# A change to a kernel

A Trainium2 kernel in raw Bass. Each change is traced through the code before it is run; then its result is given, and at the end why.

## The inputs

The reference program's inputs, by name, type and shape:

~~~text
x: float32 [6250, 128]
src: int32 [100000]
dst: int32 [100000]
L0_gnn_W: float32 [128, 128]
L0_gnn_att_src: float32 [8, 16]
L0_gnn_att_dst: float32 [8, 16]
L0_gnn_bias: float32 [128]
L0_gnn_bn_gamma: float32 [128]
L0_gnn_bn_beta: float32 [128]
L1_gnn_W: float32 [128, 128]
L1_gnn_b: float32 [128]
L1_gnn_gamma: float32 [128]
L1_gnn_beta: float32 [128]
L2_gnn_W_pre: float32 [256, 128]
L2_gnn_b_pre: float32 [128]
L2_gnn_W_post: float32 [1664, 128]
L2_gnn_b_post: float32 [128]
L2_gnn_W_lin: float32 [128, 128]
L2_gnn_b_lin: float32 [128]
L2_gnn_gamma: float32 [128]
L2_gnn_beta: float32 [128]
L3_gnn_W_l: float32 [128, 128]
L3_gnn_b_l: float32 [128]
L3_gnn_W_r: float32 [128, 128]
L3_gnn_b_r: float32 [128]
L3_gnn_att: float32 [128]
L3_gnn_bias: float32 [128]
~~~

## The kernel

This version passes the check below. Parts that the changes do not touch are left out, as marked.

~~~python
import concourse.bass as bass
from concourse import mybir
from contextlib import ExitStack
import math
F32, I32, BF16 = mybir.dt.float32, mybir.dt.int32, mybir.dt.bfloat16
ALU, ACT, AX = mybir.AluOpType, mybir.ActivationFunctionType, mybir.AxisListType
P = 128
D = 128
N = 6250
E = 100000
TILES = -(-N // P)
LAST = N - (TILES - 1) * P
CHUNKS = -(-E // P)
FULL = E // P
TAIL = E - FULL * P
GROUP = 8
GROUPS = -(-(CHUNKS + TILES - 1) // GROUP)
STEPS = GROUPS * GROUP
IT = -(-(STEPS + GROUP) // P)
SPAD = IT * P
SLOTS = GROUP * P
BIG = 1e38
HEADS, HF = 8, 16
LN_EPS = BN_EPS = STD_EPS = 1e-5
SOFTMAX_EPS = 1e-16
SLOPE = 0.2
AVG_LOG = math.log(17.0)
SRC_ROWS = 125
SRC_COLS = E // SRC_ROWS
PICKS = -(-CHUNKS // GROUP)
PICKED = PICKS * GROUP
RING = 16
COUNTED = GROUP
# ... lines 34 to 39 stand in the diff
PNA_AHEAD = 2
def whole_program_tensors(nc, ctx):
    g = {"retired": None}
    def sb(name, shape, dt):
        g[name] = ctx.enter_context(nc.sbuf_tensor(name, shape, dt))
    g["gathered"] = [ctx.enter_context(nc.semaphore(f"gathered{b}")) for b in range(4)]
    g["rows_gathered"] = [16 * IT, 0, 0, 0]
    g["picked"] = [ctx.enter_context(nc.semaphore(f"picked{r}")) for r in range(4)]
    sb("eye", [P, P], F32)
    sb("iota_row", [P, P], F32)
    sb("iota_col", [P, 1], F32)
    sb("ones", [P, P], F32)
    sb("mhalf", [P, P], F32)
    sb("loc", [P, SPAD], F32)
    sb("src_idx", [P, SPAD], I32)
    sb("chunk_src", [P, PICKED], I32)
    sb("rows", [65, SPAD], I32)
    g["tile_row"], g["slot_row"] = g["rows"][0:1, :], g["rows"][32:33, :]
    g["batch_row"] = g["rows"][64:65, 0:GROUPS]
    sb("rs_out", [P, TILES], F32)
    sb("cnt", [P, TILES], F32)
    sb("X", [P, TILES, D], F32)
    sb("end_idx", [P, TILES], I32)
    sb("norms", [P, 6], F32)
    sb("W0", [D, D + 2 * HEADS], F32)
    sb("b0", [D, 1], F32)
    sb("W1", [D, D], F32)
    sb("b1", [D, 1], F32)
    sb("W2", [D, 2 * D], F32)
    sb("b_pre", [P, D], F32)
    sb("WF", [P, PNA_PARTS, D], F32)
    sb("b_fused", [D, 1], F32)
    sb("W3", [D, 2 * D + 1], F32)
    sb("b3", [P, 2 * D + 1], F32)
    sb("att", [D, 1], F32)
    sb("bias3", [P, D], F32)
    for name, shape, dt in (
        ("step_rows", (CHUNKS + 2, 2 * P), I32),
        ("keys", (P + SPAD * P + P,), F32),
        ("row_loc", (SPAD * P,), BF16),
        ("row_start", (SPAD * P,), BF16),
        ("row_end", (SPAD * P,), BF16),
        ("row_first", (SPAD * P,), BF16),
        ("tab0", (TILES * P, D + HEADS), F32),
        ("tab1", (TILES * P, D), F32),
        ("tab2", (TILES * P, D), F32),
        ("tab3", (TILES * P, D + 1), F32),
        ("own2", (TILES * P, D), F32),
        ("ht2", (P, TILES * P), F32),
        ("ends2", ((STEPS + 1) * P, 2 * D), F32),
    ):
        g[name] = nc.dram_tensor("dr_" + name, shape, dt, kind="Internal").ap()
    return g
def wait(eng, sem, value):
    if isinstance(value, int) and value <= 0:
        return
    eng.wait_ge(sem, value)
def wait_alone(eng, sem, value, stood):
    if isinstance(value, int) and value <= 0:
        return
    eng.wait_ge(sem, value)
    if not isinstance(value, int):
        eng.sem_inc(stood, 1)
def in_groups_of_two(eng, body):
    for k in range(GROUPS):
        body(k, k // 2, k % 2)
def in_groups_of_four(eng, body):
    for k in range(GROUPS):
        body(k, k // 4, k % 4)
def is_first(k):
    return isinstance(k, int) and k == 0
def is_last(k):
    return isinstance(k, int) and k == GROUPS - 1
def load_tiles(nc, engine, row, lo, n, top=TILES - 1):
    _, vals = nc.values_load_multi_w_load_instructions(
        row[0:1, bass.ds(lo, n)], engines=[engine], min_val=0, max_val=top,
        skip_runtime_bounds_check_because="the row is clamped to the last tile when it is built")
    return vals
def load_slots(nc, engine, g, lo):
    _, vals = nc.values_load_multi_w_load_instructions(
        g["slot_row"][:, bass.ds(lo, GROUP)], engines=[engine], min_val=0, max_val=RING * GROUP - 1,
        skip_runtime_bounds_check_because="the row holds the low bits of the chunks' numbers")
    return vals
def load_batches(nc, engine, g, k):
    _, vals = nc.values_load_multi_w_load_instructions(
        g["batch_row"][:, bass.ds(k, 1)], engines=[engine], min_val=1, max_val=PICKS)
# ... lines 126 to 141 left out
def build_steps(nc, g, x, src, dst, w, H0, XPA, lo_f, hi_f):
    with ExitStack() as ctx:
        def sb(name, shape, dt):
            return ctx.enter_context(nc.sbuf_tensor(name, shape, dt))
        sem = Semaphores(nc, g, "")
# ... lines 147 to 152 left out
        last_dst = sb("last_dst", [P, IT], I32)
        tail = sb("tail", [3, 2 * P], I32)
        fin = sb("fin", [P, IT], F32)
        big = sb("big", [P, IT], F32)
        itmp = sb("itmp", [P, IT], I32)
        iota_p = sb("iota_p", [P, IT], F32)
        iota_s = sb("iota_s", [P, SPAD], F32)
        ints = sb("ints", [P, SPAD], I32)
        intp = sb("intp", [P, IT], I32)
        before = sb("before", [P, IT, SPAD], BF16)
# ... lines 163 to 165 left out
        chunk_i = sb("chunk_i", [P, IT], I32)
        tile_c = sb("tile_c", [P, IT], F32)
        edges = sb("edges", [P, IT, 2 * P], I32)
# ... lines 169 to 182 left out
        by_chunk = sb("by_chunk", [P, IT, P], I32)
        by_chunk_f = sb("by_chunk_f", [P, IT, P], F32)
        slots = sb("slots", [33, SPAD], I32)
        ready = sb("ready", [65, GROUPS], I32)
        raw = sb("raw", [SRC_ROWS, SRC_COLS], I32)
# ... lines 188 to 209 left out
        weight_loads = [
            (g["WF"][:], w["L2_gnn_W_post"].rearrange("(k p) d -> p k d", p=P)),
            (g["b0"][:], w["L0_gnn_bias"].unsqueeze(1)),
            (g["W1"][:], w["L1_gnn_W"]), (g["b1"][:], w["L1_gnn_b"].unsqueeze(1)),
# ... lines 214 to 218 left out
            (g["att"][:], w["L3_gnn_att"].unsqueeze(1)), (g["bias3"][:], w["L3_gnn_bias"].partition_broadcast(P)),
        ] + [(g["norms"][:, i:i + 1], w[name].unsqueeze(1)) for i, name in enumerate((
# ... lines 221 to 272 left out
        with nc.Block() as block:
            @block.gpsimd
            def _(pool):
# ... lines 276 to 300 left out
                for k in range(IT):
                    pool.indirect_dma_start(
                        out=edges[:, k, :], out_offset=None, in_=g["step_rows"][:, :],
                        in_offset=bass.IndirectOffsetOnAxis(ap=chunk_i[:, k:k + 1], axis=0)).then_inc(gathered, 16)
# ... lines 305 to 307 left out
            def _(sp):
                clear_retired(g, sp)
                sp.dma_start(raw[:], src.rearrange("(p c) -> p c", p=SRC_ROWS)).then_inc(raw_in, 16)
                sp.dma_start(g["step_rows"][0:FULL, 0:P],
                             src[0:FULL * P].rearrange("(c e) -> c e", e=P)).then_inc(copied, 16)
# ... lines 313 to 315 left out
                sp.dma_start(tail[0:1, 0:TAIL], src[FULL * P:E].unsqueeze(0)).then_inc(tail_in, 16)
                sp.dma_start(tail[0:1, P:P + TAIL], dst[FULL * P:E].unsqueeze(0)).then_inc(tail_in, 16)
# ... lines 318 to 324 left out
                sp.dma_start(last_dst[FULL - whole * P:CHUNKS - whole * P, whole:whole + 1],
                             dst[E - 1:E].unsqueeze(0)).then_inc(last_in, 16)
# ... lines 327 to 330 left out
                sp.dma_start(g["X"][0:LAST, TILES - 1, :], x[whole_tiles:N, :]).then_inc(x_in[4], 16)
                sp.dma_start(by_chunk[:, 0:whole, :], src[0:whole * P * P].rearrange("(k p e) -> p k e", p=P, e=P)).then_inc(by_chunk_in, 16)
                sp.dma_start(by_chunk[0:FULL - whole * P, whole, :],
                             src[whole * P * P:FULL * P].rearrange("(p e) -> p e", e=P)).then_inc(by_chunk_in, 16)
                sp.dma_start(by_chunk[FULL - whole * P:CHUNKS - whole * P, whole, 0:TAIL], src[FULL * P:E].unsqueeze(0)).then_inc(by_chunk_in, 16)
# ... lines 336 to 340 left out
                sp.dma_start(g["keys"][0:P].unsqueeze(0), padrow[:]).then_inc(keys_out, 16)
                sp.dma_start(g["keys"][P + SPAD * P:2 * P + SPAD * P].unsqueeze(0), padrow[:]).then_inc(keys_out, 16)
# ... lines 343 to 345 left out
                table = g["tab0"].rearrange("(t p) d -> p t d", p=P)
                def store_row(row, tile):
                    sp.dma_start(g[row].rearrange("(k p e) -> p k e", p=P, e=P), tile[:]).then_inc(rows_out, 16)
                for j in range(NCN):
                    sp.wait_ge(n_xpa, j + 1)
                    sp.dma_start(table[:, own_tiles(j), :], XPA[:, own_tiles(j), 0:D + HEADS]).then_inc(tab_out, 16)
# ... lines 352 to 395 left out
            def _(dve):
# ... lines 397 to 472 left out
                for h, width in enumerate((HALF // GROUP, GROUPS - HALF // GROUP)):
# ... lines 474 to 478 left out
                V.tensor_single_scalar(g["slot_row"], slots[32:33, :], RING * GROUP - 1, op=ALU.bitwise_and).then_inc(readied, 1)
# ... lines 480 to 486 left out
                V_tile = tile_c[:].unsqueeze(2).to_broadcast([P, IT, P])
# ... lines 488 to 517 left out
                V.tensor_tensor(v[:], v[:], carried_own[:].unsqueeze(2).to_broadcast([P, IT, P]), ALU.mult).then_inc(first_step, 1)
# ... lines 519 to 533 left out
            def _(pe):
# ... lines 535 to 566 left out
                def turn_edges(k):
                    wait(pe, edges_taken, k - 1)
                    for j, m in enumerate((locp[:, k, :], ef[:, k, 0:P], by_chunk_f[:, k, :])):
# ... lines 570 to 591 left out
def per_feature(v, tiles=TILES):
    return v.unsqueeze(1).to_broadcast([P, tiles, v.shape[1]])
class ResidualNorm:
    def __init__(self, nc, g, ctx, name, norm, ch, products, rows_ring, residual=True):
# ... lines 596 to 598 left out
        def sb(n, shape, dt=F32):
            return ctx.enter_context(nc.sbuf_tensor(name + n, shape, dt))
        self.sem = sem = Semaphores(nc, g, name)
# ... lines 602 to 650 left out
    def column_stats(self, dve, j):
        lo = j * self.ch * P
        dve.wait_ge(self.ut_in, j + 1)
        self.nc.vector.bn_stats(self.cs[:, j, :], self.UT[:, lo:min(N, lo + self.ch * P)]).then_inc(self.col_stats, 1)
# ... lines 655 to 736 left out
class Count:
    def __init__(self, eng, sem, before):
        self.eng, self.sem, self.n = eng, sem, before
    def then(self, ins):
        ins.then_inc(self.sem, 1)
        self.n = self.n + 1
        self.eng.wait_ge(self.sem, self.n)
def gather_step(g, pool, table, out, step, gathered):
    pool.indirect_dma_start(out=out, out_offset=None, in_=table,
                            in_offset=bass.IndirectOffsetOnAxis(ap=g["src_idx"][:, step:step + 1], axis=0)).then_inc(gathered, 16)
def onehot_rows(nodes, loc, k):
    return (nodes[:].unsqueeze(1).to_broadcast([P, GROUP, P]),
            loc[:, bass.ds(k * GROUP, GROUP)].unsqueeze(2).to_broadcast([P, GROUP, P]))
def gat_pass(nc, g, table, XPA, ACC, lo_f, hi_f):
    heads, hd, AC = HEADS, HF, ACC.shape[2]
    own_slope, destination = XPA[:, :, D:D + heads], XPA[:, :, D + heads:D + 2 * heads]
    WC = D + heads
    ROWS = GROUP * heads
    CHANGES = GROUP + 2
    with ExitStack() as ctx:
        def sb(n, shape, dt=F32):
            return ctx.enter_context(nc.sbuf_tensor("e_" + n, shape, dt))
        def ps(n, shape):
            return ctx.enter_context(nc.psum_tensor("e_" + n, shape, F32))
        sem = Semaphores(nc, g, "e_")
        G = sb("G", [P, 4, GROUP, WC])
# ... lines 763 to 802 left out
        before, beyond = ET[0:ROWS, 192:193], ET[0:ROWS, 200:201]
# ... lines 804 to 847 left out
        mm_done = sem("mm_done")
# ... lines 849 to 856 left out
        with nc.Block() as block:
            @block.gpsimd
            def _(pool):
                for k in range(GROUPS):
                    b = k % 4
                    for s in range(GROUP):
# ... lines 863 to 879 left out
                        gather_step(g, pool, table[:, :], G[:, b, s, 0:WC], k * GROUP + s, gathered[b])
# ... lines 881 to 885 left out
            def _(sp):
                clear_retired(g, sp)
                def body(k, i, b):
                    c = b % 2
                    wait(sp, st_done, k - 1)
                    sp.dma_start(LR[:, c, :], g["row_loc"][bass.ds(k * SLOTS, SLOTS)].partition_broadcast(P)).then_inc(locrow_in[c], 16)
                    if is_first(k):
                        for j, row in enumerate(("row_first", "row_end")):
# ... lines 894 to 896 left out
                    for t, row in ((MS, "row_start"), (ME, "row_end"), (MF, "row_first")):
                        steps = g[row][bass.ds(k * SLOTS, SLOTS)].rearrange("(s e) -> s e", e=P)
# ... lines 899 to 901 left out
            def _(act):
# ... lines 903 to 910 left out
                def squares(k, b, steps):
                    if steps[0] == 0:
                        nc.scalar.copy(LOC[:, b, :], g["loc"][:, bass.ds(k * GROUP, GROUP)]).then_inc(loc_in, 1)
# ... lines 914 to 926 left out
                def whole_steps(k, b):
                    wait_alone(act, beyond_done, k - 1, stood)
                    nc.scalar.copy(passed[:, b % 2].rearrange("o d (h s) -> o d h s", h=heads),
                                   whole[:, bass.ds(k, 1)].rearrange("o k d s -> o (k d) s").unsqueeze(2).to_broadcast([1, 2, heads, GROUP])
                                   ).then_inc(passed_in, 1)
                def onehots(k, b):
                    wait_alone(act, apart_done, 2 * k + 2, stood)
                    wait_alone(act, mm_done, GROUP * (k - 1), stood)
# ... lines 935 to 953 left out
            def _(dve):
# ... lines 955 to 958 left out
                V.tensor_copy(iota_rep[:], g["iota_row"][0:SRC_ROWS, :].unsqueeze(2).to_broadcast([SRC_ROWS, P, COUNTED])).then_inc(numbered, 1)
# ... lines 960 to 981 left out
                def edge_scores(k, i, b):
# ... lines 983 to 986 left out
                    V.tensor_tensor(Z[:], G[:, b, :, D:WC], Z[:], ALU.add).then_inc(summed, 1)
# ... lines 988 to 998 left out
                def over_steps(k, b):
# ... lines 1000 to 1007 left out
                    V.scalar_tensor_tensor(row_f[:, :, 0], from_f[:, :, GROUP - 1], last_of[:, bass.ds(k, 1)], ends_last,
# ... lines 1009 to 1019 left out
                def differences(k, b):
# ... lines 1021 to 1023 left out
                    V.tensor_tensor(RH[:, p, :, WC:AC], stab.rearrange("p h s -> p s h"),
                                    has[:, bass.ds(k * GROUP, GROUP)].unsqueeze(2).to_broadcast([P, GROUP, heads]), ALU.mult)
                def weighted_rows(k, b, parts):
                    if parts[0] == 0:
                        dve.wait_ge(p_done, k + 1)
                    for part in parts:
                        steps = slice(part * GROUP // 4, (part + 1) * GROUP // 4)
                        V.tensor_tensor(RH[:, b % 2, steps, 0:D].rearrange("p s (h f) -> p s h f", h=heads),
                                        G[:, b, steps, 0:D].rearrange("p s (h f) -> p s h f", h=heads),
                                        weight[:, steps, :].unsqueeze(3).to_broadcast([P, GROUP // 4, heads, hd]),
                                        ALU.mult).then_inc(rh_done, 1)
                def factors_of_nodes(k):
                    dve.wait_ge(factors_done, k + 1)
                    V.tensor_scalar(R[:], factors, others[:, bass.ds(k, 1)], None, ALU.max).then_inc(r_done, 1)
                def tiles_of(k):
                    return load_tiles(nc, mybir.EngineType.DVE, g["tile_row"], k * GROUP, GROUP)
                def rescale(k, tiles):
                    dve.wait_ge(r_done, k + 1)
                    dve.wait_ge(acc_done, CHANGES * k + 1)
                    for cols in (slice(0, D), slice(D, WC)):
                        rows = ACC[:, bass.ds(tiles[0], 1), cols].rearrange("p o (h f) -> p (o h) f", h=heads)
                        V.tensor_tensor(rows, rows, R[:].unsqueeze(2).to_broadcast([P, heads, rows.shape[2]]),
                                        ALU.mult).then_inc(acc_done, 1)
                def add(k, tiles, steps):
                    for s in steps:
                        dst = ACC[:, bass.ds(tiles[s], 1), :].rearrange("p o c -> p (o c)")
                        if s % 3 == 0:
                            dve.wait_ge(mm_done, GROUP * k + min(s + 3, GROUP))
                        dve.wait_ge(acc_done, CHANGES * k + 3 + s)
                        V.tensor_tensor(dst, dst, OUT[:, s // 3, (s % 3) * AC:(s % 3 + 1) * AC], ALU.add).then_inc(acc_done, 1)
                def sources_apart(k):
                    wait(dve, counted, k)
                    cols = bass.ds(k * COUNTED, COUNTED)
                    V.tensor_tensor(eq_lo[:], iota_rep[:], lo_f[:, cols].unsqueeze(1).to_broadcast([SRC_ROWS, P, COUNTED]), ALU.is_equal)
                    V.tensor_tensor(eq_hi[:], iota_rep[:, 0:TILES, :], hi_f[:, cols].unsqueeze(1).to_broadcast([SRC_ROWS, TILES, COUNTED]),
# ... lines 1059 to 1091 left out
            def _(pe):
                def tiles_of(k):
                    return load_tiles(nc, mybir.EngineType.PE, g["tile_row"], k * GROUP, GROUP)
                def destinations(k, b, tiles):
                    pe.wait_ge(st_done, k + 1)
                    wait(pe, summed, 2 * k - 1 if not is_first(k) else 0)
                    for s, t in enumerate(tiles):
                        ins = nc.tensor.matmul(dp[:, s], ST[:, b % 2, s * P:(s + 1) * P],
                                               split[:, bass.ds(t, 1)].rearrange("p o c h -> p (o c h)"), start=True, stop=True)
# ... lines 1101 to 1121 left out
                def sums(k, b, steps):
                    if steps[0] == 0:
                        pe.wait_ge(s_done, k + 1)
                    for s in steps:
# ... lines 1126 to 1129 left out
                        nc.tensor.matmul(OUT[:, s // 3, (s % 3) * AC:(s % 3 + 1) * AC], S[:, b % 2, s, :], RH[:, b % 2, s, :],
                                         start=True, stop=True).then_inc(mm_done, 1)
# ... lines 1132 to 1172 left out
def gatv2_pass(nc, g, table, minus_xr, ACC, att):
    AC = D + 1
    HALF = GROUP // 2
    with ExitStack() as ctx:
        def sb(n, shape, dt=F32):
            return ctx.enter_context(nc.sbuf_tensor("v_" + n, shape, dt))
        sem = Semaphores(nc, g, "v_")
        G = sb("G", [P, 4, GROUP, AC + 1])
        XR = sb("XR", [P, TILES, 3, D], BF16)
# ... lines 1182 to 1208 left out
        NODES = ctx.enter_context(nc.psum_tensor("v_NODES", [P, 512], F32))
        ROWS = ctx.enter_context(nc.psum_tensor("v_ROWS", [P, 512], F32))
        nodes = NODES[:, 0:P]
        weights, factors = NX[:, 0:GROUP], NX[:, GROUP:2 * GROUP]
        scores, columns = ROWS[0:GROUP, 0:P], ROWS[:, P:P + GROUP]
        last_row, before = ROWS[0:1, 160:160 + GROUP], ROWS[0:GROUP, 192:193]
# ... lines 1215 to 1251 left out
        mm_done = sem("mm_done")
# ... lines 1253 to 1257 left out
        with nc.Block() as block:
            @block.gpsimd
            def _(pool):
                pool.memset(G[:, :, :, 0:1], 1.0).then_inc(start, 1)
                for k in range(GROUPS):
                    b = k % 4
                    for s in range(GROUP):
# ... lines 1265 to 1281 left out
                        gather_step(g, pool, table[:, :], G[:, b, s, 1:AC + 1], k * GROUP + s, gathered[b])
            @block.sync
            def _(sp):
# ... lines 1285 to 1291 left out
                def body(k, i, b):
                    c = b % 2
                    wait(sp, st_done, k - 1)
                    sp.dma_start(LR[:, c, :], g["row_loc"][bass.ds(k * SLOTS, SLOTS)].partition_broadcast(P)).then_inc(locrow_in[c], 16)
                    wait(sp, drop_done, k - 1)
                    for t, row in ((MS, "row_start"), (ME, "row_end"), (MF, "row_first")):
                        sp.dma_start(t[:, c, :], g[row][bass.ds(k * SLOTS, SLOTS)].rearrange("(s e) -> s e", e=P)).then_inc(masks_in[c], 16)
# ... lines 1299 to 1302 left out
            def _(act):
# ... lines 1304 to 1329 left out
                def weighted_rows(k, b):
# ... lines 1331 to 1334 left out
                    for s in range(GROUP):
                        wait_alone(act, mm_done, GROUP * (k - 1) + s + 1, stood)
                        nc.scalar.activation(RH[:, s, :], G[:, b, s, 0:AC], ACT.Copy, scale=PW[:, s:s + 1]).then_inc(rh_done, 1)
# ... lines 1338 to 1353 left out
            def _(dve):
                V = nc.vector
                V.memset(state[:, 0:1], -BIG).then_inc(start, 1)
                V.tensor_copy(nodes, g["iota_row"][:]).then_inc(start, 1)
# ... lines 1358 to 1390 left out
                def onehots(k, b):
                    wait(dve, mm_done, GROUP * (k - 1))
                    V.tensor_tensor(S[:, b % 2], *onehot_rows(nodes, g["loc"], k), ALU.is_equal).then_inc(s_done, 1)
                def over_steps(k, i, b):
# ... lines 1395 to 1401 left out
                    V.tensor_tensor_scan(out=state[:, lo + 1:lo + 1 + GROUP], data0=whole[:, bass.ds(k * GROUP, GROUP)], data1=last_row,
# ... lines 1403 to 1411 left out
                def columns_out(k, b):
                    dve.wait_ge(columns_done, k + 1)
                    V.tensor_tensor(cols[:], columns, G[:, b, :, D + 1], ALU.add).then_inc(cols_in, 1)
                def factors_of_nodes(k, b):
                    dve.wait_ge(pw_done, k + 1)
                    V.tensor_tensor(R[:, b % 2, :], PW[:, GROUP:2 * GROUP], others[:, bass.ds(k * GROUP, GROUP)], ALU.max).then_inc(r_done, 1)
                def tiles_of(k):
                    return load_tiles(nc, mybir.EngineType.DVE, g["tile_row"], k * GROUP, GROUP)
                def add(k, b, tiles, steps):
# ... lines 1421 to 1425 left out
                    for s in steps:
                        dst = ACC[:, bass.ds(tiles[s], 1), :].rearrange("p o c -> p (o c)")
                        if s % 3 == 0 or s == steps[0]:
                            dve.wait_ge(mm_done, GROUP * k + min(3 * (s // 3) + 3, GROUP))
# ... lines 1430 to 1459 left out
            def _(pe):
                def tiles_of(k):
                    return load_tiles(nc, mybir.EngineType.PE, g["tile_row"], k * GROUP, GROUP)
                def destinations(k, b, tiles, h):
# ... lines 1464 to 1467 left out
                    for s in range(HALF):
                        step = h * HALF + s
                        for part in range(3):
                            ins = nc.tensor.matmul(NX[:, s * P:(s + 1) * P],
                                                   XR[:, bass.ds(tiles[step], 1), part, :].rearrange("p o d -> p (o d)"),
                                                   ST[:, b % 2, step * P:(step + 1) * P], start=(part == 0), stop=(part == 2))
                    ins.then_inc(nx_done, 1)
                def turn(k, i, b, h):
# ... lines 1476 to 1478 left out
                    for s in range(h * HALF, (h + 1) * HALF):
                        ins = nc.tensor.transpose(GT[:, s * P:(s + 1) * P], G[:, b, s, 1:D + 1], g["eye"][:])
# ... lines 1481 to 1494 left out
                    wait_alone(pe, state_done, k + 1, stood)
                    nc.tensor.transpose(before, state[:, GROUP * b:GROUP * (b + 1)], g["eye"][0:1, 0:1]).then_inc(before_done, 1)
                def turn_weights(k):
                    if not is_last(k):
                        pe.wait_ge(nxs_done, 2 * k + 4)
                    pe.wait_ge(fac_done, k + 1)
                    nc.tensor.matmul(factors, fac[:].to_broadcast([GROUP, P]), g["eye"][0:GROUP, 0:GROUP], start=True, stop=True)
                    wait_alone(pe, pr_done, k + 1, stood)
                    nc.tensor.transpose(weights, PR[:], g["eye"][0:GROUP, 0:GROUP]).then_inc(weights_done, 1)
                def sums(k, b, steps):
                    if steps[0] == 0:
                        pe.wait_ge(s_done, k + 1)
                    for s in steps:
                        if s % 3 == 0:
                            wait(pe, acc_done, PARTS + GROUP * (k - 1) + min(s + 3, GROUP) if not is_first(k) else 0)
                        pe.wait_ge(rh_done, GROUP * k + s + 1)
                        nc.tensor.matmul(OUT[:, s // 3, (s % 3) * AC:(s % 3 + 1) * AC], S[:, b % 2, s, :], RH[:, s, :],
                                         start=True, stop=True).then_inc(mm_done, 1)
                for h in range(2):
                    ins = nc.tensor.matmul(OUT[:, h, 0:SPAD // 2], g["ones"][0:1, :], g["loc"][0:1, h * SPAD // 2:(h + 1) * SPAD // 2],
                                           start=True, stop=True)
                ins.then_inc(step_nodes, 1)
                tiles = tiles_of(0)
                pe.wait_ge(start, 6)
                for h in range(2):
                    destinations(0, 0, tiles, h)
                    turn(0, 0, 0, h)
                edge_scores(0)
                tiles = tiles_of(1)
                destinations(1, 1, tiles, 0)
                turn(1, 0, 1, 0)
                def body(k, i, b):
                    nxt, then = (k + 1, i + (b + 1) // 4, (b + 1) % 4), (k + 2, i + (b + 2) // 4, (b + 2) % 4)
                    if not is_last(k):
                        tiles = tiles_of(k + 1)
                    step_scores(k)
                    if not is_first(k):
                        sums(k - 1, b + 1, range(0, 3))
                    last_of_steps(k)
                    if not is_last(k):
                        destinations(k + 1, b + 1, tiles, 1)
                        turn(*nxt, 1)
                    before_steps(k, b)
                    if not is_first(k):
                        sums(k - 1, b + 1, range(3, GROUP))
                    if not (isinstance(k, int) and k >= GROUPS - 2):
                        tiles = tiles_of(k + 2)
                        turn(*then, 0)
                    turn_weights(k)
                    if not is_last(k):
                        edge_scores(k + 1)
                    if not (isinstance(k, int) and k >= GROUPS - 2):
                        destinations(k + 2, b, tiles, 0)
                in_groups_of_four(pe, body)
                sums(GROUPS - 1, GROUPS - 1, range(GROUP))
        sem.retire()
        for b in range(4):
            g["rows_gathered"][b] += 16 * GROUP * (GROUPS // 4)
def sum_pass(nc, g, table, ACC, w):
    name = "s_"
    AC = D + 1
    PER = 3
    LAG = -(-(TILES - 1) // GROUP)
    with ExitStack() as ctx:
        sem = Semaphores(nc, g, name)
        G = ctx.enter_context(nc.sbuf_tensor(name + "G", [P, RING * GROUP, AC], F32))
        S = ctx.enter_context(nc.sbuf_tensor(name + "S", [P, 2, GROUP, P], F32))
        OUT = ctx.enter_context(nc.psum_tensor(name + "OUT", [P, 2, 3, 512], F32))
        NODES = ctx.enter_context(nc.psum_tensor(name + "NODES", [P, P], F32))
        FUSED = ctx.enter_context(nc.psum_tensor(name + "FUSED", [P, 512], F32))
        WL = ctx.enter_context(nc.sbuf_tensor(name + "WL", [P, D], F32))
        WT = ctx.enter_context(nc.sbuf_tensor(name + "WT", [P, 4, P], F32))
        b_post = ctx.enter_context(nc.sbuf_tensor(name + "b_post", [P, 1], F32))
        b_lin = ctx.enter_context(nc.sbuf_tensor(name + "b_lin", [P, 1], F32))
        b_l = ctx.enter_context(nc.sbuf_tensor(name + "b_l", [P, 1], F32))
        BATCHES = -(-PNA_PARTS // 4)
        picked = g["picked"]
        weights_in = sem("weights_in")
        w_turned = sem("w_turned")
        wt_in = sem("wt_in")
# ... lines 1575 to 1580 stand in the diff
        mm_done = sem("mm_done")
# ... lines 1582 to 1596 stand in the diff
                                     (b_lin[:], w["L2_gnn_b_lin"].unsqueeze(1)), (b_l[:], w["L3_gnn_b_l"].unsqueeze(1))):
                    act.dma_start(tile, weight).then_inc(weights_in, 16)
                for q in range(BATCHES):
                    width = len(batch(q))
                    turned = width + (1 if q == BATCHES - 1 else 0)
                    act.wait_ge(w_turned, q + 1)
                    nc.scalar.copy(WT[:, 0:turned, :], FUSED[:, 0:turned * P].rearrange("p (u n) -> p u n", n=P)).then_inc(wt_in, 1)
                    act.wait_ge(w_product, q + 1)
                    if q == BATCHES - 1:
                        nc.scalar.activation(g["W3"][:, D:D + 1], FUSED[:, 4 * P - 3:4 * P - 2], ACT.Copy, scale=SLOPE)
                        nc.scalar.activation(g["b3"][:, D:D + 1], FUSED[:, 4 * P - 2:4 * P - 1], ACT.Copy, scale=SLOPE)
# ... lines 1608 to 1619 stand in the diff
                def add(k, b):
                    tiles = load_tiles(nc, mybir.EngineType.DVE, g["tile_row"], k * GROUP, GROUP)
                    dve.wait_ge(mm_done, k + 1)
                    for s, t in enumerate(tiles):
                        dst = ACC[:, bass.ds(t, 1), :].rearrange("p o c -> p (o c)")
                        dve.wait_ge(acc_done, k * GROUP + 1 + s)
                        V.tensor_tensor(dst, dst, OUT[:, b, s // PER, (s % PER) * AC:(s % PER + 1) * AC],
                                        ALU.add).then_inc(acc_done, 1)
                V.memset(G[:, :, D:AC], 1.0).then_inc(start, 1)
                V.memset(ACC[:], 0.0).then_inc(acc_done, 1)
                V.tensor_copy(NODES[:], g["iota_row"][:]).then_inc(nodes_in, 1)
                dve.wait_ge(nodes_in, 1)
                def body(k, i, b):
                    wait(dve, mm_done, k - 1)
                    V.tensor_tensor(S[:, b], *onehot_rows(NODES, g["loc"], k), ALU.is_equal).then_inc(s_done, 1)
                    if not (isinstance(k, int) and k == 0):
                        add(k - 1, 1 - b)
                in_groups_of_two(dve, body)
                add(GROUPS - 1, 1)
                dve.wait_ge(acc_done, GROUP * GROUPS + 1)
            @block.tensor
            def _(pe):
                pe.wait_ge(weights_in, 16 * 4)
                for q in range(BATCHES):
                    wait(pe, w_done, q)
                    for u, k in enumerate(batch(q)):
                        ins = nc.tensor.transpose(FUSED[:, u * P:(u + 1) * P], g["WF"][:, k, :], g["eye"][:])
                    if q == BATCHES - 1:
                        ins = nc.tensor.transpose(FUSED[:, len(batch(q)) * P:(len(batch(q)) + 1) * P], g["W3"][:, 0:D], g["eye"][:])
                    ins.then_inc(w_turned, 1)
                    pe.wait_ge(wt_in, q + 1)
                    for u in range(len(batch(q))):
                        ins = nc.tensor.matmul(FUSED[:, u * D:(u + 1) * D], WT[:, u, :], WL[:], start=True, stop=True)
                    if q == BATCHES - 1:
                        nc.tensor.matmul(FUSED[:, 4 * P - 3:4 * P - 2], WT[:, len(batch(q)), :], g["att"][:], start=True, stop=True)
                        nc.tensor.matmul(FUSED[:, 4 * P - 2:4 * P - 1], b_l[:].to_broadcast([D, P]), g["att"][:], start=True, stop=True)
                        ins = nc.tensor.matmul(FUSED[:, 4 * P - 1:4 * P], WL[:], b_post[:], start=True, stop=True)
                    ins.then_inc(w_product, 1)
                pe.wait_ge(start, 1)
                def body(k, i, b):
                    slots = load_slots(nc, mybir.EngineType.PE, g, k * GROUP)
                    batches = load_batches(nc, mybir.EngineType.PE, g, k)
                    wait(pe, acc_done, 1 + GROUP * (k - 1) if not isinstance(k, int) or k >= 2 else 0)
                    pe.wait_ge(s_done, k + 1)
                    pe.wait_ge(landed, batches)
                    for s, slot in enumerate(slots):
                        ins = nc.tensor.matmul(OUT[:, b, s // PER, (s % PER) * AC:(s % PER + 1) * AC], S[:, b, s, :],
                                               G[:, bass.ds(slot, 1), :].rearrange("p o c -> p (o c)"), start=True, stop=True)
                    ins.then_inc(mm_done, 1)
                in_groups_of_two(pe, body)
        sem.retire()
class PnaFinish:
    def __init__(self, nc, g, ctx, XR):
        self.nc, self.g = nc, g
        flat = XR[:].rearrange("p t d -> p (t d)")
        ends, own = PNA_RING * PNA_CP * 2 * D, PNA_RING * PNA_CP * D
        self.LH = flat[:, 0:ends].rearrange("p (r u m d) -> p r u m d", r=PNA_RING, u=PNA_CP, m=2)
        self.OWN = flat[:, ends:ends + own].rearrange("p (r u d) -> p r u d", r=PNA_RING, u=PNA_CP)
        self.rd, self.has, self.s1, self.s2 = (flat[:, ends + own + i * TILES:ends + own + (i + 1) * TILES] for i in range(4))
        self.lh_in = [ctx.enter_context(nc.semaphore(f"lh_in{b}")) for b in range(PNA_RING)]
        self.own_in = [ctx.enter_context(nc.semaphore(f"own_in{b}")) for b in range(PNA_RING)]
        self.own = g["own2"].rearrange("(t p) d -> p t d", p=P)
    def ahead(self, chunks):
        return [(j, u, j * PNA_CP + u) for j in range(chunks) for u in range(PNA_CP)]
    def ends_of_tile(self, pool, j, u, t, rows=(STEPS + 1) * P):
        pool.indirect_dma_start(out=self.LH[:, j % PNA_RING, u].rearrange("p m d -> p (m d)"), out_offset=None, in_=self.g["ends2"][0:rows, :],
                                in_offset=bass.IndirectOffsetOnAxis(ap=self.g["end_idx"][:, t:t + 1], axis=0)).then_inc(self.lh_in[j % PNA_RING], 16)
    def own_rows(self, sp, j):
        tiles = slice(j * PNA_CP, min((j + 1) * PNA_CP, TILES))
        sp.dma_start(self.OWN[:, j % PNA_RING, 0:tiles.stop - tiles.start, :], self.own[:, tiles, :]).then_inc(self.own_in[j % PNA_RING], 16)
    def rows_of_counts(self, dve, chain, logs):
        self.nc.vector.tensor_scalar(self.rd, self.g["cnt"][:], 1.0, None, ALU.max).then_inc(chain, 1)
        self.nc.vector.tensor_scalar(self.has, self.g["cnt"][:], 0.0, None, ALU.is_gt)
    def factors_of_counts(self, dve, chain, logs):
        V = self.nc.vector
        dve.wait_ge(logs, 1)
        V.reciprocal(self.rd, self.rd)
        V.tensor_scalar(self.s1, self.s2, 1.0 / AVG_LOG, None, ALU.mult).then_inc(chain, 1)
        dve.wait_ge(chain, 2)
        V.reciprocal(self.s2, self.s1).then_inc(chain, 1)
        dve.wait_ge(chain, 3)
def moments_pass(nc, g, table, extremes, ACC, fin):
    name = "m_"
    Q = 4
    PAIRS = GROUP // 2
    with ExitStack() as ctx:
        def sb(n, shape, dt=F32):
            return ctx.enter_context(nc.sbuf_tensor(name + n, shape, dt))
        sem = Semaphores(nc, g, name)
        G = sb("G", [P, Q, GROUP, D])
# ... lines 1710 to 1722 left out
        whole = sb("whole", [P, TILES], I32)
        digits_i = sb("digits_i", [P, 3, TILES], I32)
# ... lines 1725 to 1729 left out
        tile_base = sb("tile_base", [P, TILES], I32)
# ... lines 1731 to 1758 left out
        with nc.Block() as block:
            @block.gpsimd
            def _(pool):
                for k in range(GROUPS):
                    if k == 1:
                        pool.iota(tile_base[:], pattern=[[P, TILES]], base=P - 1, channel_multiplier=0).then_inc(based, 1)
                    for s in range(GROUP):
# ... lines 1766 to 1778 left out
                        gather_step(g, pool, table[:, :], G[:, k % Q, s, :], k * GROUP + s, gathered[k % Q])
# ... lines 1780 to 1786 left out
            def _(sp):
                clear_retired(g, sp)
                rows = extremes.rearrange("(s p) c -> p s c", p=P)
                def masks(k, b):
                    sp.dma_start(MS[:, b, :], g["row_start"][bass.ds(k * SLOTS, SLOTS)].partition_broadcast(P)).then_inc(masks_in[b], 16)
                def body(k, i, b):
# ... lines 1793 to 1795 left out
                    for q in range(PAIRS):
                        sp.wait_ge(xb_done, PAIRS * k + q + 1)
                        sp.dma_start(rows[:, bass.ds(k * GROUP + 2 * q + 1, 2), :], XB[:, b % 2, q]).then_inc(stored[b % 2][q], 16)
# ... lines 1799 to 1810 left out
            def _(act):
# ... lines 1812 to 1815 left out
                def squares(k, i, b):
                    wait_alone(act, gathered[b], base[b] + 16 * GROUP * (i + 1), stood)
                    wait_alone(act, pair_done, PAIRS * (k - 1), stood)
                    nc.scalar.activation(SQ[:, b % 2], G[:, b], ACT.Square).then_inc(sq_done, 1)
# ... lines 1820 to 1825 left out
                def onehots(k, b):
                    nc.scalar.copy(LOC[:, b % 2, :], g["loc"][:, bass.ds(k * GROUP, GROUP)]).then_inc(loc_in, 1)
# ... lines 1828 to 1850 left out
            def _(dve):
                V = nc.vector
                def tiles_of(k):
                    return load_tiles(nc, mybir.EngineType.DVE, g["tile_row"], k * GROUP, GROUP)
                def add(k, tiles, pairs):
                    for q in pairs:
                        dve.wait_ge(pair_done, PAIRS * k + q + 1)
                        for s in (2 * q, 2 * q + 1):
                            dst = ACC[:, bass.ds(tiles[s], 1), :].rearrange("p o c -> p (o c)")
# ... lines 1860 to 1890 left out
                def body(k, i, b):
# ... lines 1892 to 1896 left out
                    for m, (mask, op) in enumerate(((MN[:, c], ALU.min), (MS[:, b, :], ALU.max))):
# ... lines 1898 to 1908 left out
            def _(pe):
                def turn(k, i, b):
                    wait(pe, scanned, 2 * k)
                    pe.wait_ge(gathered[b], base[b] + 16 * GROUP * (i + 1))
                    for s in range(GROUP):
                        ins = nc.tensor.transpose(GT[:, s * P:(s + 1) * P], G[:, b, s, :], g["eye"][:])
# ... lines 1915 to 1923 left out
                def sums(k, b, pairs):
# ... lines 1925 to 1928 left out
                    for q in pairs:
# ... lines 1930 to 1933 left out
                        for s in (2 * q, 2 * q + 1):
                            lo = (s % 2) * 2 * D
                            nc.tensor.matmul(OUT[:, q % 3, lo:lo + D], S[:, c, s, :], G[:, b, s, :], start=True, stop=True)
# ... lines 1937 to 1951 left out
                for m, rows in enumerate((not_later, all_ones)):
# ... lines 1953 to 1961 left out
def gat_to_gcn(nc, g, ACC, XPA, H0):
    with ExitStack() as ctx:
        def sb(n, shape):
            return ctx.enter_context(nc.sbuf_tensor("f0_" + n, shape, F32))
        st = ResidualNorm(nc, g, ctx, "r0_", 0, CH, False, 4)
        sem = st.sem
# ... lines 1968 to 1978 left out
        with nc.Block() as block:
# ... lines 1980 to 2022 left out
            def _(dve):
# ... lines 2024 to 2028 left out
                c.then(V.tensor_tensor(r[:], big, none[:].unsqueeze(2).to_broadcast(th), ALU.add))
# ... lines 2030 to 2039 left out
                def by_head(rows, weight, j, done):
                    heads = rows[:, st.tiles(j), 0:D].rearrange("p t (h f) -> p t h f", h=HEADS)
                    V.tensor_tensor(heads, heads, weight[:, st.tiles(j), :].unsqueeze(3).to_broadcast([P, st.width(j), HEADS, HF]),
# ... lines 2043 to 2051 left out
                for j in range(st.n + 3):
# ... lines 2053 to 2058 left out
                    if i >= 0:
                        dve.wait_ge(st.h_done, i + 1)
                        V.tensor_tensor(T[:, st.tiles(i), :], st.H[:, i % st.R, 0:st.width(i), :],
                                        g["rs_out"][:, st.tiles(i)].unsqueeze(2).to_broadcast([P, st.width(i), D]),
                                        ALU.mult).then_inc(st.taken, 1)
        sem.retire()
def gcn_to_pna(nc, g, ACC):
    with ExitStack() as ctx:
        def sb(n, shape, dt=F32):
            return ctx.enter_context(nc.sbuf_tensor("f1_" + n, shape, dt))
        st = ResidualNorm(nc, g, ctx, "r1_", 1, CH, True, 4)
        sem = st.sem
# ... lines 2071 to 2083 left out
        with nc.Block() as block:
# ... lines 2085 to 2160 left out
            def _(dve):
# ... lines 2162 to 2164 left out
                for j in range(st.n + 3):
                    if j < st.n:
                        rows = ACC[:, st.tiles(j), 0:D]
                        dve.wait_ge(rs_root, j + 1)
                        V.tensor_tensor(rows, rows, rs_in[:, st.tiles(j)].unsqueeze(2).to_broadcast([P, st.width(j), D]),
# ... lines 2170 to 2185 left out
def pna_to_gatv2(nc, g, ACC, XR, fin):
    CP = PNA_CP
    RING = PNA_RING
    PARTS = 13
    URING = 3
    with ExitStack() as ctx:
        def sb(n, shape, dt=F32):
            return ctx.enter_context(nc.sbuf_tensor("f2_" + n, shape, dt))
        st = ResidualNorm(nc, g, ctx, "r2_", 2, CP, True, 3, residual=False)
        sem = st.sem
        mean, sq, T = ACC[:, :, 0:D], ACC[:, :, D:2 * D], ACC[:, :, 0:D + 1]
        OWN, LH = fin.OWN, fin.LH
        HR = sb("HR", [P, RING, CP * P])
# ... lines 2199 to 2205 left out
        hr_in = [sem(f"hr_in{b}") for b in range(RING)]
# ... lines 2207 to 2224 left out
        with nc.Block() as block:
            @block.gpsimd
            def _(pool):
                for j in range(PNA_AHEAD, st.n):
                    wait(pool, p_turned, upto[j - RING] if j >= RING else 0)
# ... lines 2230 to 2235 left out
            def _(sp):
                clear_retired(g, sp)
                for j in range(st.n):
                    w = st.width(j)
                    if j >= RING:
                        sp.wait_ge(added, j - RING + 1)
                        sp.wait_ge(lh_added, j - RING + 1)
                        sp.wait_ge(p_product, upto[j - RING])
                        fin.own_rows(sp, j)
                    sp.dma_start(HR[:, j % RING, 0:w * P], g["ht2"][:, st.cols(j)]).then_inc(hr_in[j % RING], 16)
# ... lines 2246 to 2296 left out
            def _(pe):
                def turn(t):
# ... lines 2299 to 2304 left out
                    for a, part in enumerate((mean[:, t, :], LH[:, j % RING, u, 0, :], LH[:, j % RING, u, 1, :], sq[:, t, :])):
                        ins = nc.tensor.transpose(st.TP[:, t % 2, a * P:(a + 1) * P], part, g["eye"][:])
                    ins.then_inc(p_turned, 1)
                def multiply(t):
# ... lines 2309 to 2311 left out
                    if u == 0:
                        pe.wait_ge(hr_in[j % RING], 16 * (j // RING + 1))
# ... lines 2314 to 2316 left out
                    nc.tensor.matmul(OP[:, t % 2, 0:D], HR[:, j % RING, u * P:(u + 1) * P], g["WF"][:, 0, :],
# ... lines 2318 to 2347 left out
            def _(dve):
                V = nc.vector
                def by_tile(v, j):
                    return v[:, st.tiles(j)].unsqueeze(2).to_broadcast([P, st.width(j), D])
                def moments(j):
# ... lines 2353 to 2355 left out
                    own = OWN[:, j % RING, 0:w, :]
                    dve.wait_ge(own_in[j % RING], 16 * (j // RING + 1))
                    V.tensor_tensor(own, own, by_tile(has, j), ALU.mult).then_inc(owned, 1)
                def deviations(j):
# ... lines 2360 to 2364 left out
                    V.tensor_tensor(mean[:, tl, :], mean[:, tl, :], OWN[:, j % RING, 0:w, :], ALU.add).then_inc(added, 1)
                    dve.wait_ge(varied, j + 1)
                    V.tensor_scalar(sq[:, tl, :], sq[:, tl, :], 0.0, STD_EPS, ALU.max, ALU.add).then_inc(clipped, 1)
                def ends_of_runs(j):
                    w = st.width(j)
                    ends = LH[:, j % RING, 0:w]
                    dve.wait_ge(lh_in[j % RING], 16 * sum(st.width(i) for i in range(j % RING, j + 1, RING)))
                    dve.wait_ge(owned, j + 1)
                    V.tensor_tensor(ends, ends, OWN[:, j % RING, 0:w, :].unsqueeze(2).to_broadcast([P, w, 2, D]), ALU.add).then_inc(lh_added, 1)
# ... lines 2374 to 2414 left out
def layer_gat(nc, g, w):
    with ExitStack() as ctx:
        g["loc_end"] = ctx.enter_context(nc.sbuf_tensor("loc_end", [P, SPAD], F32))
        H0 = ctx.enter_context(nc.sbuf_tensor("H0", [P, TILES, D], F32))
        XPA = ctx.enter_context(nc.sbuf_tensor("XPA", [P, TILES, D + 2 * HEADS], F32))
        lo_f = ctx.enter_context(nc.sbuf_tensor("lo_f", [SRC_ROWS, SRC_COLS], BF16))
        hi_f = ctx.enter_context(nc.sbuf_tensor("hi_f", [SRC_ROWS, SRC_COLS], BF16))
        build_steps(nc, g, w["x"], w["src"], w["dst"], w, H0, XPA, lo_f, hi_f)
        ACC = ctx.enter_context(nc.sbuf_tensor("ACC0", [P, TILES, D + 2 * HEADS], F32))
        gat_pass(nc, g, g["tab0"], XPA, ACC, lo_f, hi_f)
        gat_to_gcn(nc, g, ACC, XPA, H0)
def layer_gcn(nc, g, w):
    with ExitStack() as ctx:
        ACC = ctx.enter_context(nc.sbuf_tensor("ACC1", [P, TILES, D + 1], F32))
        sum_pass(nc, g, g["tab1"], ACC, w)
        gcn_to_pna(nc, g, ACC)
def layer_pna(nc, g, XR):
    with ExitStack() as ctx:
        ACC = ctx.enter_context(nc.sbuf_tensor("ACC2", [P, TILES, 2 * D], F32))
# ... lines 2434 to 2436 left out
def layer_gatv2(nc, g, XR, out):
    with ExitStack() as ctx:
        sem = Semaphores(nc, g, "z_")
        ACC = ctx.enter_context(nc.sbuf_tensor("ACC3", [P, TILES, D + 1], F32))
        gatv2_pass(nc, g, g["tab3"], XR, ACC, g["att"][:])
        rd = ctx.enter_context(nc.sbuf_tensor("rd3", [P, TILES], F32))
# ... lines 2443 to 2447 left out
        with nc.Block() as block:
# ... lines 2449 to 2474 left out
            def _(sp):
# ... lines 2476 to 2481 left out
                sp.dma_start(out[whole:N, :], g["X"][0:LAST, TILES - 1, :]).then_inc(stored, 16)
                sp.wait_ge(stored, 16 * NCH)
def gnn_kernel(nc, w, out):
    with ExitStack() as ctx:
# ... lines 2486 to 2488 left out
        with nc.sbuf_tensor("XR3n", [P, TILES, D], F32) as XR:
            layer_pna(nc, g, XR)
            layer_gatv2(nc, g, XR, out)
_INS = ['x', 'src', 'dst', 'L0_gnn_W', 'L0_gnn_att_src', 'L0_gnn_att_dst', 'L0_gnn_bias', 'L0_gnn_bn_gamma',
# ... lines 2493 to 2495 left out
def kernel(**inputs):
# ... lines 2497 to 2501 left out
    for name in _INS:
        a = _np.ascontiguousarray(inputs[name])
        arrays[f"in_{name}_dram"] = a
        args[name] = nc.dram_tensor(f"in_{name}_dram", a.shape, mybir.dt.from_np(a.dtype), kind="ExternalInput").ap()
    out = nc.dram_tensor("out_dram", (N, D), F32, kind="ExternalOutput").ap()
# ... lines 2507 to 2509 left out
~~~

## The check

Each version is built for the chip and then run in the instruction-level simulator with its race detector on. The run must end, and the outputs must be finite and agree with the reference within bounds. A version can fail by a data race, a semaphore race, a deadlock, NaN or inf, wrong values, a read of memory that it has not written, or a refusal by the build. The simulator fills memory that was never written with NaN and refuses most reads of bytes that still belong to an earlier tile.

## Change 1, to the kernel above

~~~diff
--- before.py
+++ after.py
@@ -34,6 +34,9 @@
 COUNTS = SRC_COLS // COUNTED
 CH = 4
 NCH = -(-TILES // CH)
+SP_CHUNKS = [j * GROUP + GROUP - 1 for j in range(8, PICKS - 3, 5)]
+ACT_CHUNKS = [j * GROUP + GROUP - 1 for j in range(10, PICKS - 2, 5)]
+ROW_STEP = 16
 PNA_PARTS = 13
 PNA_CP = 3
 PNA_RING = 5
@@ -1575,6 +1578,10 @@
         w_product = sem("w_product")
         w_done = sem("w_done")
         landed = sem("landed")
+        index_in = [sem("sp_index_in"), sem("act_index_in")]
+        rows_in = [sem("sp_rows_in"), sem("act_rows_in")]
+        by_queue = (SP_CHUNKS, ACT_CHUNKS)
+        INDEX = [ctx.enter_context(nc.sbuf_tensor(name + f"INDEX{q}", [1, len(by_queue[q]), P], I32)) for q in range(2)]
         start = sem("start")
         nodes_in = sem("nodes_in")
         s_done = sem("s_done")
@@ -1582,15 +1589,43 @@
         acc_done = sem("acc_done")
         def batch(q):
             return range(4 * q, min(4 * (q + 1), PNA_PARTS))
+        def chunks_of(j):
+            return [c for c in range(j * GROUP, (j + 1) * GROUP) if c not in SP_CHUNKS and c not in ACT_CHUNKS]
+        def gathers_until(j):
+            return sum(len(chunks_of(i)) for i in range(j % 4, j + 1, 4))
+        def rows_until(q, j):
+            return ROW_STEP * P * sum(c < (j + 1) * GROUP for c in by_queue[q])
+        def rows_by_register(eng, kind, q):
+            srcs = w["src"]
+            for n, c in enumerate(by_queue[q]):
+                eng.dma_start(INDEX[q][:, n, :], srcs[c * P:(c + 1) * P].unsqueeze(0)).then_inc(index_in[q], 16)
+            eng.wait_ge(index_in[q], 16 * len(by_queue[q]))
+            for n, c in enumerate(by_queue[q]):
+                j = c // GROUP
+                wait(eng, mm_done, j - RING + LAG + 1 if j >= RING else 0)
+                for p in range(0, P, GROUP):
+                    _, nodes = nc.values_load_multi_w_load_instructions(
+                        INDEX[q][0:1, n, p:p + GROUP], engines=[kind], min_val=0, max_val=N - 1,
+                        skip_runtime_bounds_check_because="the sources are numbers of nodes")
+                    for u, node in enumerate(nodes):
+                        eng.dma_start(G[p + u:p + u + 1, c % (RING * GROUP), 0:D], table[bass.ds(node, 1), :]).then_inc(rows_in[q], ROW_STEP)
         with nc.Block() as block:
             @block.gpsimd
             def _(pool):
+                def report(j):
+                    pool.wait_ge(picked[j % 4], 16 * gathers_until(j))
+                    for q in range(2):
+                        if j * GROUP + GROUP - 1 in by_queue[q]:
+                            pool.wait_ge(rows_in[q], rows_until(q, j))
+                    pool.sem_inc(landed, 1)
                 for j in range(PICKS):
-                    wait(pool, picked[j % 4], 16 * GROUP * (j // 4))
                     wait(pool, mm_done, j - RING + LAG + 1 if j >= RING else 0)
-                    for c in range(j * GROUP, (j + 1) * GROUP):
+                    for c in chunks_of(j):
+                        if c % GROUP == 3 and j >= 1:
+                            report(j - 1)
                         pool.indirect_dma_start(out=G[:, c % (RING * GROUP), 0:D], out_offset=None, in_=table[:, :],
                                                 in_offset=bass.IndirectOffsetOnAxis(ap=g["chunk_src"][:, c:c + 1], axis=0)).then_inc(picked[j % 4], 16)
+                report(PICKS - 1)
             @block.scalar
             def _(act):
                 for tile, weight in ((WL[:], w["L2_gnn_W_lin"]), (b_post[:], w["L2_gnn_b_post"].unsqueeze(1)),
@@ -1608,12 +1643,11 @@
                         nc.scalar.activation(g["b_fused"][:], FUSED[:, 4 * P - 1:4 * P], ACT.Identity, bias=b_lin[:])
                     nc.scalar.copy(g["WF"][:, batch(q).start:batch(q).stop, :], FUSED[:, 0:width * D].rearrange("p (u d) -> p u d", d=D)).then_inc(w_done, 1)
                 act.wait_ge(w_done, BATCHES)
+                rows_by_register(act, mybir.EngineType.Activation, 1)
             @block.sync
             def _(sp):
                 clear_retired(g, sp)
-                for j in range(PICKS):
-                    sp.wait_ge(picked[j % 4], 16 * GROUP * (j // 4 + 1))
-                    sp.sem_inc(landed, 1)
+                rows_by_register(sp, mybir.EngineType.SP, 0)
             @block.vector
             def _(dve):
                 V = nc.vector
~~~

### Trace

1. Hunks in diff order.
 - Constants: `SP_CHUNKS`, `ACT_CHUNKS`, `ROW_STEP = 16`.
 - In `sum_pass`: semaphores `index_in[2]`, `rows_in[2]`, and SBUF `INDEX0` and `INDEX1`.
 - Helpers `chunks_of`, `gathers_until`, `rows_until`, and `rows_by_register`, which loads node numbers into registers and issues one DMA per row into `G`.
 - Pool: loses `wait(pool, picked[j % 4], 16 * GROUP * (j // 4))`, skips the listed chunks, gains `report`, which waits and increments `landed`.
 - ACT: runs `rows_by_register` for queue 1 after `w_done`.
 - SP: loses the `picked`/`landed` loop, runs `rows_by_register` for queue 0.

2. Constants by hand. CHUNKS = 782, TILES = 49, GROUPS = 104, PICKS = ceil(782/8) = 98, LAG = ceil(48/8) = 6. `SP_CHUNKS` takes j = 8, 13, 18, ..., 93: 18 chunks, c = 71, 111, 151, ..., 751. `ACT_CHUNKS` takes j = 10, 15, ..., 95: 18 chunks, the last c = 767. The two lists are disjoint. The largest slice of `src` ends at 768 * 128 = 98304, below E = 100000, so no slice runs out of bounds.

3. Space. Each `INDEX` holds 18 * 128 * 4 = 9216 bytes, 18432 together. `G` is 128 * 129 * 4 = 66048, `S` 8192, `ACC1` 25284, `WL` and `WT` 2560. The whole-program tensors add to about 54 KB, of which `X` is 25088 and `WF` 6656. The total is near 175 KB, well below the roughly 208 KiB that the Trainium skill's SBUF page gives as usable. No refusal follows from space.

4. Are the row DMAs legal and in the right place? `G[p + u:p + u + 1, c % (RING * GROUP), 0:D]` is one partition by 128 fp32, and the source is one row of `tab1`; both are fp32, so there is no cast and SP or ACT may issue them. The index loads take `INDEX[q][0:1, n, p:p + GROUP]`, eight values, as many as `load_tiles` takes. They follow `eng.wait_ge(index_in[q], 16 * len(by_queue[q]))`, which is 288, the sum of all 18 loads, so that wait cannot pass on part of them. Row p receives the node of edge c*128+p. The column `D:AC` keeps the ones from the memset, which writes disjoint bytes.

5. May a row overwrite a slot still in use? Chunk 151 (j = 18) uses slot 23, last held by chunk 23 of batch 2. Its issuer waits `mm_done` >= 18 - 16 + 6 + 1 = 9, the same bound that Pool uses for its own gathers of that batch. For j = 8, 10, 13 and 15 the slots are fresh, and no wait is made. The slot reuse closes on the `mm_done` line.

6. The wait removed from Pool. `picked[0]` counts batches 0, 4, 8. Before batch 4 is issued, `report(0)` has run inside batch 1 at c = 11, where `c % GROUP == 3`. That report waits `picked[0] >= 16 * gathers_until(0)` = 128. In batch 8, seven gathers are issued, and `gathers_until(8)` = 8 + 8 + 7 = 23, giving 368. Batch 12 cannot be issued before `report(8)`, made in batch 9. So on `picked` only one batch per semaphore is outstanding. The removed wait is replaced in effect.

7. Can the loops block each other? Pool in batch j waits `mm_done` >= j - 9, so group j - 10 must be done. That group's steps need chunks no later than batch j - 10, or so, since steps are at least as many as chunks; the report of batch j - 9 was already made in batch j - 8. ACT begins its rows after `w_done`, which depends on PE's weight block, and PE runs that block before its first `landed` wait. SP has no dependency on ACT. The last batch is closed by `report(PICKS - 1)`. No cycle appears.

8. Now `rows_in`. SP issues the 128 DMAs of chunk 71 (j = 8), each with `.then_inc(rows_in[q], ROW_STEP)`. The next chunk is 111, j = 13. Its guard is `wait(eng, mm_done, j - RING + LAG + 1 if j >= RING else 0)`, and 13 < 16, so the value is 0 and nothing is waited. The 128 DMAs of chunk 111 increment the same `rows_in[0]`. Pool in `report(8)` waits `rows_until(0, 8)` = 16 * 128 * 1 = 2048. The count needed by the first chunk can be filled by increments of the second. Does something order the completions?

9. All these DMAs are issued by SP, on one queue. The Trainium skill's DMA page says that completion is not FIFO per issuing engine, and that when two DMAs in flight share one semaphore, a wait for the earlier one's count can pass before its data landed; it asks for one semaphore per in-flight slot. Issue order therefore does not close the question. Between chunks 71 and 111 no wait on `rows_in[0]` stands in SP: its only waits are on `index_in` and `mm_done`.

10. Does it happen only at the start? The trip j = 18 waits `mm_done` >= 9. Group 8 being done implies that batch 8 or so has landed, so chunk 71 is complete; it does not imply `report(13)`. Chunk 151 can hence be in flight together with chunk 111 while Pool waits `rows_until(0, 13)` = 4096. At j = 93 the guard is `mm_done` >= 84, and the report of batch 88 is not implied. Queue 1 has the same shape: j = 10 and j = 15 are both below RING and share `rows_in[1]`, and `report(10)` waits 2048. Only the last report of each queue (j = 93 with 36864, j = 95 with 36864) waits for every increment. The other 34 waits can be met by different increments.

11. What follows if such a wait passes early? `pool.sem_inc(landed, 1)` lets PE read slot `c % 128` while some row is still in flight, which would be an unordered write and read of `G`. That data hazard comes out of the ambiguous wait, so the semaphore is the root. The other in-flight counts keep separate semaphores (`picked[j % 4]`, `gathered[b]`, `lh_in[j % RING]`) or wait for the full sum, so `rows_in` departs from that pattern.

12. Remaining places. `landed` now has a single incrementing engine, Pool, in batch order, and each increment follows explicit waits. The values of `rows_in` reach 36864; the Trainium skill does not state a ceiling for a semaphore, so nothing is rested on it. `ROW_STEP` is 16, as the skill requires for DMA semaphores.

13. Weighing. Space, addressing, slot reuse, `picked` and progress all close. The one open fault is `rows_in[q]`: one counter per queue for two or more chunks in flight, with intermediate waits of 2048, 4096 and so on. It stands on every schedule as an ambiguous wait, first at `report(8)`, and the stale read of `G` is only its possible consequence. The forecast is a semaphore race; a pass remains possible if the check treats completions on one hardware queue as ordered.

Verdict before the run: it fails with a semaphore race (chance of passing: 23 in 100).

### Result

The version failed with a semaphore race.

~~~text
SemaphoreRace: Pool (I-34397) waits for semaphore $231 s_sp_rows_in >= 2048, which can be met by SP (I-53262) (incremented it to 16), SP (I-53267) (incremented it to 32), SP (I-53272) (incremented it to 48), SP (I-53277) (incremented it to 64), SP (I-53282) (incremented it to 80), SP (I-53287) (incremented it to 96), SP (I-53292) (incremented it to 112), SP (I-53297) (incremented it to 128), SP (I-53319) (incremented it to 144), SP (I-53324) (incremented it to 160), SP (I-53329) (incremented it to 176), SP (I-53334) (incremented it to 192), SP (I-53339) (incremented it to 208), SP (I-53344) (incremented it to 224), SP (I-53349) (incremented it to 240), SP (I-53354) (incremented it to 256), SP (I-53376) (incremented it to 272), SP (I-53381) (incremented it to 288), SP (I-53386) (incremented it to 304), SP (I-53391) (incremented it to 320), SP (I-53396) (incremented it to 336), SP (I-53401
~~~

## Trying a fix

Step 8 found this fault: Pool's wait for `s_sp_rows_in` >= 2048 is `report(8)`, needing chunk 71, while SP adds chunk 111's increments unwaited. The message is cut. Each chunk must start after its queue's earlier rows completed; one line in `rows_by_register` serves both queues.

~~~diff
--- before.py
+++ after.py
@@ -1603,4 +1603,5 @@
             for n, c in enumerate(by_queue[q]):
                 j = c // GROUP
+                wait(eng, rows_in[q], ROW_STEP * P * n)
                 wait(eng, mm_done, j - RING + LAG + 1 if j >= RING else 0)
                 for p in range(0, P, GROUP):
~~~

Chunk n is issued only after all 2048 * n earlier counts have arrived, so its increments are ordered after every increment that Pool's previous wait counted, even if Pool has not yet waited. The new waits depend only on DMAs already issued, so no cycle is added, and no semaphore or space is used. What remains is a fault hidden behind the first one, such as a limit on the unchanged final count of 36864. Chance of passing: 80 in 100.

The patched version passed the check.

The run confirms that the added `wait(eng, rows_in[q], ROW_STEP * P * n)` cures the race and that no second fault shows in the check; the patched version was not run on a chip. It gives up the overlap of neighbouring chunks on one queue. The cause's "Each chunk must start after its queue's earlier rows completed" holds for a single shared counter with intermediate waits: with separate counters some overlap could stay.

## Why change 1 failed

The rule behind the message: on a shared counter, an increment that a wait does not count must be ordered after that wait or after the increments that it counts.

Before the change Pool waited for `16 * GROUP * (j // 4)` before it reused a `picked` counter; the new `rows_in` counters got no such wait.

A chip is at risk too: the Trainium skill's DMA page tells of stale reads when DMAs in flight share a semaphore. An early `landed` would let PE read old bytes of `G` (not run).

The trace in hindsight. The forecast of the trace was right. Steps 8 and 9 decided it, and they hold.

Step 10 is false where it says "Group 8 being done implies that batch 8 or so has landed, so chunk 71 is complete". Group 8 ends at step 71, and a chunk's step can trail its number by up to TILES - 1 = 48, so `mm_done` >= 9 assures only chunks through 71 - 48 = 23, batch 2. That is the bound slot reuse needs, and nothing in it keeps chunk 71 from being in flight at chunk 151. The fault is therefore wider than that step says. For the order of its `rows_in` counts the patched version does not rest on this bound, since its issuer waits for the rows themselves.

Step 7's "SP has no dependency on ACT" holds only for direct waits. SP waits for `mm_done`, PE's weight block before it waits for `wt_in` from ACT, and Pool's reports, which PE waits for through `landed`, wait for ACT's rows. No deadlock follows from this: the patched version keeps these waits and passed.

The first result settles step 13's doubt for the wait on `rows_in`: this checker does not count the increments that DMAs in flight on one hardware queue make to one semaphore as ordered.

To carry over. When gathers are replaced by many DMAs counted on one semaphore per queue, check for each intermediate wait whether the issuer can start the next chunk before that count is complete. If it can, make the issuer wait for the semaphore's earlier chunks, or for a signal given after the consumer's wait on them, before it adds to it again; alternating semaphores, each with that same wait, leave neighbouring chunks free to overlap.
